# Chunk-2 normalised activations: a DMA transpose added to the ScalarE evacuation step, with its own semaphore

A Trainium2 kernel in raw Bass for eight cores, reviewed for correctness before it was run.

## The reference

~~~python
import numpy as np
import jax
import jax.numpy as jnp
def _softmax(x, axis=-1):
    return jax.nn.softmax(x, axis=axis)
def _gelu(x):
    return jax.nn.gelu(x, approximate=True)
def _silu(x):
    return jax.nn.silu(x)
def _sigmoid(x):
    return jax.nn.sigmoid(x)
def _layernorm(x, axis=-1, eps=1e-5):
    m = jnp.mean(x, axis=axis, keepdims=True)
    v = jnp.var(x, axis=axis, keepdims=True)
    return (x - m) / jnp.sqrt(v + eps)
def _scatter_add(tgt, idx, src, axis=0):
    return tgt.at[idx].add(src)
def _segment_sum(src, seg, n):
    return jax.ops.segment_sum(src, seg, n)
kernel_name = 'mk_prb_d1_jaxref_1024_92bada'
def setup_inputs(seed: int = 0):
    np.random.seed(seed)
    _w = jnp.asarray
    def _L0_attn_setup():
        import jax, jax.numpy as jnp
        import numpy as np
        import math
        NEG_INF = -1e+38
        def wkv_scan(w, u, k, v):
            B, T, C = k.shape
            def step(carry, kv_t):
                a, b, pp = carry
                kt, vt = kv_t
                ww = u + kt
                q = jnp.maximum(pp, ww)
                e1 = jnp.exp(pp - q)
                e2 = jnp.exp(ww - q)
                y = (e1 * a + e2 * vt) / (e1 * b + e2)
                ww2 = pp + w
                q2 = jnp.maximum(ww2, kt)
                e1b = jnp.exp(ww2 - q2)
                e2b = jnp.exp(kt - q2)
                return ((e1b * a + e2b * vt, e1b * b + e2b, q2), y)
            init = (jnp.zeros((B, C), k.dtype), jnp.zeros((B, C), k.dtype), jnp.full((B, C), NEG_INF, k.dtype))
            kT = jnp.swapaxes(k, 0, 1)
            vT = jnp.swapaxes(v, 0, 1)
            _, ys = jax.lax.scan(step, init, (kT, vT))
            return jnp.swapaxes(ys, 0, 1)
        key = jax.random.key(seed)
        B, T, C = (16, 1024, 1024)
        k1, k2, k3, k4 = jax.random.split(key, 4)
        x = jax.random.normal(k1, (B, T, C), dtype=jnp.float32)
        scale = 0.02
        Wk = jax.random.normal(k2, (C, C), dtype=jnp.float32) * scale
        Wr = jax.random.normal(k3, (C, C), dtype=jnp.float32) * scale
        Wo = jax.random.normal(k4, (C, C), dtype=jnp.float32) * scale
        h = np.arange(C, dtype=np.float64)
        decay_speed = -5.0 + 8.0 * (h / (C - 1)) ** (0.7 + 1.3 * 1)
        zigzag = ((np.arange(C) + 1) % 3 - 1) * 0.5
        time_first = np.ones(C) * math.log(0.3) + zigzag
        return {'x': x, 'Wk': Wk, 'Wr': Wr, 'Wo': Wo, 'time_decay': jnp.asarray(decay_speed, dtype=jnp.float32), 'time_first': jnp.asarray(time_first, dtype=jnp.float32)}
    _L0_attn_in = _L0_attn_setup()
    def _L0_ffn_setup():
        import jax, jax.numpy as jnp
        import numpy as np
        DIM = 1024
        HIDDEN = 3072
        SCALE = 1.0 / 127.0
        def _dequant(w_int, dtype):
            return w_int.astype(dtype) * jnp.asarray(SCALE, dtype)
        key = jax.random.key(seed)
        k_x, k_g, k_u, k_d = jax.random.split(key, 4)
        x = jax.random.normal(k_x, (4, 2048, DIM), dtype=jnp.float32)
        w_gate = jax.random.randint(k_g, (HIDDEN, DIM), -127, 128, dtype=jnp.int32)
        w_up = jax.random.randint(k_u, (HIDDEN, DIM), -127, 128, dtype=jnp.int32)
        w_down = jax.random.randint(k_d, (DIM, HIDDEN), -127, 128, dtype=jnp.int32)
        return {'x': x, 'w_gate': w_gate, 'w_up': w_up, 'w_down': w_down}
    _L0_ffn_in = _L0_ffn_setup()
    _d = {
        "L0_attn_x": _L0_attn_in["x"],
        "L0_attn_Wk": _L0_attn_in["Wk"],
        "L0_attn_Wr": _L0_attn_in["Wr"],
        "L0_attn_Wo": _L0_attn_in["Wo"],
        "L0_attn_time_decay": _L0_attn_in["time_decay"],
        "L0_attn_time_first": _L0_attn_in["time_first"],
        "L0_ffn_w_gate": _L0_ffn_in["w_gate"],
        "L0_ffn_w_up": _L0_ffn_in["w_up"],
        "L0_ffn_w_down": _L0_ffn_in["w_down"],
    }
    _x0 = _d["L0_attn_x"]
    _d["L0_attn_x"] = jax.random.normal(jax.random.fold_in(jax.random.key(seed), 1), (8, 4096, 1024), dtype=_x0.dtype)
    del _x0
    return _d
def reference(L0_attn_x, L0_attn_Wk, L0_attn_Wr, L0_attn_Wo, L0_attn_time_decay, L0_attn_time_first, L0_ffn_w_gate, L0_ffn_w_up, L0_ffn_w_down):
    def _L0_attn_ref(x, Wk, Wr, Wo, time_decay, time_first):
        import jax, jax.numpy as jnp
        import numpy as np
        import math
        NEG_INF = -1e+38
        def wkv_scan(w, u, k, v):
            B, T, C = k.shape
            def step(carry, kv_t):
                a, b, pp = carry
                kt, vt = kv_t
                ww = u + kt
                q = jnp.maximum(pp, ww)
                e1 = jnp.exp(pp - q)
                e2 = jnp.exp(ww - q)
                y = (e1 * a + e2 * vt) / (e1 * b + e2)
                ww2 = pp + w
                q2 = jnp.maximum(ww2, kt)
                e1b = jnp.exp(ww2 - q2)
                e2b = jnp.exp(kt - q2)
                return ((e1b * a + e2b * vt, e1b * b + e2b, q2), y)
            init = (jnp.zeros((B, C), k.dtype), jnp.zeros((B, C), k.dtype), jnp.full((B, C), NEG_INF, k.dtype))
            kT = jnp.swapaxes(k, 0, 1)
            vT = jnp.swapaxes(v, 0, 1)
            _, ys = jax.lax.scan(step, init, (kT, vT))
            return jnp.swapaxes(ys, 0, 1)
        k = jnp.einsum('btc,hc->bth', x, Wk)
        r = jnp.einsum('btc,hc->bth', x, Wr)
        v = r
        w = -jnp.exp(time_decay)
        y = wkv_scan(w, time_first, k, v)
        out = jax.nn.sigmoid(r) * y
        return jnp.einsum('bth,ch->btc', out, Wo)
    def _L0_ffn_ref(x, w_gate, w_up, w_down):
        import jax, jax.numpy as jnp
        import numpy as np
        DIM = 1024
        HIDDEN = 3072
        SCALE = 1.0 / 127.0
        def _dequant(w_int, dtype):
            return w_int.astype(dtype) * jnp.asarray(SCALE, dtype)
        wg = _dequant(w_gate, x.dtype)
        wu = _dequant(w_up, x.dtype)
        wd = _dequant(w_down, x.dtype)
        gate = jnp.einsum('bsd,hd->bsh', x, wg)
        up = jnp.einsum('bsd,hd->bsh', x, wu)
        h = jax.nn.silu(gate) * up
        return jnp.einsum('bsh,dh->bsd', h, wd)
    x = L0_attn_x
    xn = _layernorm(x, axis=-1)
    x = x + _L0_attn_ref(xn, L0_attn_Wk, L0_attn_Wr, L0_attn_Wo, L0_attn_time_decay, L0_attn_time_first) + _L0_ffn_ref(xn, L0_ffn_w_gate, L0_ffn_w_up, L0_ffn_w_down)
    return x
~~~

## The kernel before

This version passed the check below.

~~~python
import numpy as np
import concourse.bass as bass
import concourse.mybir as mybir
from concourse.bass_utils import run_bass_kernel_spmd
from contextlib import ExitStack
F32 = mybir.dt.float32
BF16 = mybir.dt.bfloat16
I32 = mybir.dt.int32
Act = mybir.ActivationFunctionType
Alu = mybir.AluOpType
AX = mybir.AxisListType.X
NCORE = 8
T = 4096
C = 1024
HID = 3072
D = 128
TC = 512
NCH = T // TC
G = C // D
HG = HID // D
NT = TC // D
R = 4
NX = 4
NXR = 4
NM_INIT = 1.0e30
EPS = 1e-5
GU = [(0, 0), (0, 1), (0, 2), (1, 0), (1, 1), (1, 2)]
for g0 in range(1, G):
    GU += [(0, 3 * g0), (1, 3 * g0), (0, 3 * g0 + 1), (1, 3 * g0 + 1), (0, 3 * g0 + 2), (1, 3 * g0 + 2)]
GU += [(c0, h0) for c0 in range(2, NCH) for h0 in range(HG)]
KR = [(s0 % 2, s0 // 2) for s0 in range(2 * G)] + [(c0, g0) for c0 in range(2, NCH) for g0 in range(G)]
SLOTS = [("tr", l0) for l0 in range(NT)]
SLOTS += [("gu", 0), ("tr", 4), ("gu", 1), ("tr", 5), ("gu", 2), ("tr", 6), ("tr", 7), ("kr", 0)]
for s0 in range(1, 2 * G):
    SLOTS += [("gu", 3 * s0), ("gu", 3 * s0 + 1), ("gu", 3 * s0 + 2), ("kr", s0)]
for c0 in range(NCH):
    if c0 >= 2:
        SLOTS += [("gu", HG * c0 + h0) for h0 in range(HG)]
    for g0 in range(G):
        if 1 <= c0 < NCH - 1:
            SLOTS.append(("kr", G * (c0 + 1) + g0))
        if c0 + 2 < NCH and g0 % 2 == 1:
            SLOTS.append(("tr", NT * (c0 + 2) + g0 // 2))
SLOT_AT = {u: q for q, u in enumerate(SLOTS)}
RING = []
RING_AT = {}
RING_END = []
for kind0, i0 in SLOTS:
    if kind0 == "tr":
        continue
    c0, row0 = GU[i0] if kind0 == "gu" else KR[i0]
    use0 = 0 if c0 < 2 else c0 - 1
    if (kind0, row0, use0) not in RING:
        RING.append((kind0, row0, use0))
        RING_END.append(0)
    n0 = RING.index((kind0, row0, use0))
    RING_AT[(kind0, i0)] = n0
    RING_END[n0] = i0 + 1
NU = len(RING)
NS = HG + G
def build_nc():
    nc = bass.Bass("TRN2", target_bir_lowering=False)
    x_hbm = nc.dram_tensor("x_tm", [T, C], F32, kind="ExternalInput").ap()
    gu_hbm = nc.dram_tensor("w_gu", [HG, D, 2048], I32, kind="ExternalInput").ap()
    kr_hbm = nc.dram_tensor("w_kr", [G, D, 2048], F32, kind="ExternalInput").ap()
    wd_hbm = nc.dram_tensor("w_dn", [D, 2, HG * 512], I32, kind="ExternalInput").ap()
    wo_hbm = nc.dram_tensor("w_o", [D, 2, G * 512], F32, kind="ExternalInput").ap()
    td_hbm = nc.dram_tensor("td_in", [D, G], F32, kind="ExternalInput").ap()
    tf_hbm = nc.dram_tensor("tf_in", [D, G], F32, kind="ExternalInput").ap()
    out_hbm = nc.dram_tensor("out_tm", [T, C], F32, kind="ExternalOutput").ap()
    gu_bfd = nc.dram_tensor("gu_bfd", [HG, D, 2048], BF16, kind="Internal").ap()
    kr_bfd = nc.dram_tensor("kr_bfd", [G, D, 2048], BF16, kind="Internal").ap()
    es = ExitStack()
    with es:
        sem = {}
        names = ["io_td", "io_tf", "s_etd", "v_w", "s_ew", "g_id", "v_c",
                 "t_tr", "t_g", "t_u", "t_k", "t_r", "t_out",
                 "s_sil", "s_rstd", "s_xt", "s_ev", "s_es", "s_ek", "s_rec",
                 "v_bn", "v_nb", "v_ev", "v_nm", "v_h", "v_zA", "v_den", "v_op", "v_add"]
        names += [f"ldc{i}" for i in range(R)] + [f"ldb{i}" for i in range(R)] + [f"wb{i}" for i in range(R)]
        names += [f"xl{i}" for i in range(NX)] + [f"xa{i}" for i in range(NX)]
        names += [f"xr{i}" for i in range(NXR)] + [f"st{i}" for i in range(NXR)]
        names += [f"wd{i}" for i in range(8)] + ["wo0", "wo1"]
        for name in names:
            sem[name] = es.enter_context(nc.semaphore(name))
        def sb(name, shape, dt):
            return es.enter_context(nc.sbuf_tensor(name, shape, dt)).ap()
        tdt = sb("tdt", [D, G], F32)
        tft = sb("tft", [D, G], F32)
        etd = sb("etd", [D, G], F32)
        wv = sb("wv", [D, G], F32)
        ewv = sb("ewv", [D, G], F32)
        euv = sb("euv", [D, G], F32)
        eps_t = sb("eps_t", [D, 1], F32)
        nm = [sb(f"nm{i}", [D, G], F32) for i in range(2)]
        esb = sb("esb", [D, G], F32)
        kmax = sb("kmax", [D, G], F32)
        stt = sb("stt", [D, G, 2], F32)
        bnst = [sb(f"bnst{i}", [D, 12], F32) for i in range(2)]
        mv = [sb(f"mv{i}", [D, 2], F32) for i in range(2)]
        lnv = [sb(f"lnv{i}", [D, 1], F32) for i in range(2)]
        rstd = [sb(f"rstd{i}", [D, 1], F32) for i in range(2)]
        nbias = [sb(f"nbias{i}", [D, 1], F32) for i in range(2)]
        ones_t = sb("ones_t", [D, D], BF16)
        ident = sb("ident", [D, D], BF16)
        wd_bf = sb("wd_bf", [D, 2, HG * 512], BF16)
        wo_bf = sb("wo_bf", [D, 2, G * 512], BF16)
        ring = [sb(f"ring{i}", [D, 2048], BF16) for i in range(R)]
        h_act = [sb(f"h_act{i}", [D, HG * TC], BF16) for i in range(2)]
        outp = [sb(f"outp{i}", [D, G * TC], BF16) for i in range(2)]
        xn = [sb(f"xn{i}", [D, G, TC], BF16) for i in range(2)]
        x_buf = [sb(f"x_buf{i}", [D, C], F32) for i in range(NX)]
        xt = [sb(f"xt{i}", [D, C], BF16) for i in range(2)]
        xres = [sb(f"xres{i}", [D, 512], F32) for i in range(NXR)]
        silu = [sb(f"silu{i}", [D, TC], F32) for i in range(3)]
        ek = sb("ek", [D, TC], F32)
        enr = sb("enr", [D, TC], F32)
        zA = sb("zA", [D, TC], F32)
        den = sb("den", [D, TC], F32)
        SAB = sb("SAB", [D, 2, TC + 4], F32)
        pair = [[es.enter_context(nc.psum_tensor(f"ps{i}_{m}", [D, 512], F32)).ap() for m in range(2)]
                for i in range(3)]
        ps_o = [es.enter_context(nc.psum_tensor(f"ps_o{i}", [D, 512], F32)).ap() for i in range(2)]
        x_first = wd_bf[:, 1, 0:2 * NX * C].bitcast(F32)
        def bank(kind, idx, m):
            return pair[SLOT_AT[(kind, idx)] % 3][m]
        def x_tile(l):
            return x_first[:, (l - NX) * C:(l - NX + 1) * C] if NX <= l < 2 * NX else x_buf[l % NX]
        def x_landed(l):
            if NX <= l < 2 * NX:
                return sem[f"xa{l - NX}"], 16
            return sem[f"xl{l % NX}"], 16 * max(1, l // NX)
        def loaded(n):
            if n < NS:
                return sem[f"ldc{n % R}"], 16 * (n // R + 1)
            return sem[f"ldb{n % R}"], 16 * ((n - NS) // R + 1)
        def unit_done(n):
            return sem["t_u" if RING[n][0] == "gu" else "t_r"], RING_END[n]
        def wb_done(n):
            return sem[f"wb{n % R}"], 16 * (n // R + 1)
        def out_rows(i):
            c, j = i // 8, i % 8
            t0 = c * TC + (j % NT) * D
            return t0, (j // NT) * 512
        with nc.Block() as blk:
            @blk.sync
            def _(sy):
                def x_load(l):
                    if l >= 2 * NX:
                        sy.wait_ge(sem["s_xt"], l - NX + 1 if l >= 3 * NX else l - 2 * NX + 1)
                    sy.dma_start(out=x_tile(l),
                                 in_=x_hbm[l * D:(l + 1) * D, :]).then_inc(x_landed(l)[0], 16)
                def res_load(i):
                    t0, c0 = out_rows(i)
                    if i >= NXR:
                        sy.wait_ge(sem[f"st{i % NXR}"], 16 * (i // NXR))
                    sy.dma_start(out=xres[i % NXR],
                                 in_=x_hbm[t0:t0 + D, c0:c0 + 512]).then_inc(sem[f"xr{i % NXR}"], 16)
                def out_store(i):
                    t0, c0 = out_rows(i)
                    sy.wait_ge(sem["v_add"], i + 1)
                    sy.dma_start(out=out_hbm[t0:t0 + D, c0:c0 + 512],
                                 in_=xres[i % NXR]).then_inc(sem[f"st{i % NXR}"], 16)
                    if i + 3 < 8 * NCH:
                        res_load(i + 3)
                for l in range(2 * NX):
                    x_load(l)
                sy.dma_start(out=tdt, in_=td_hbm).then_inc(sem["io_td"], 16)
                sy.dma_start(out=tft, in_=tf_hbm).then_inc(sem["io_tf"], 16)
                for i in range(3):
                    res_load(i)
                for n in range(NU + R):
                    if n < NU:
                        kind, row, use = RING[n]
                        scr = gu_bfd if kind == "gu" else kr_bfd
                        if use == 0:
                            sy.wait_ge(*loaded(n))
                            sy.dma_start(out=scr[row], in_=ring[n % R]).then_inc(sem[f"wb{n % R}"], 16)
                            if 12 <= n < 12 + 2 * NX and n % 2 == 0:
                                x_load(2 * NX + n // 2 - 6)
                        else:
                            sy.wait_ge(*unit_done(n - R))
                            if n - R < NS:
                                sy.wait_ge(*wb_done(n - R))
                            if use == 1:
                                sy.wait_ge(*wb_done(RING.index((kind, row, 0))))
                            sy.dma_start(out=ring[n % R], in_=scr[row]).then_inc(sem[f"ldb{n % R}"], 16)
                    m = n - R
                    if m == NS - 1:
                        for i in range(7):
                            out_store(i)
                    if m < NS:
                        continue
                    kind, row, use = RING[m]
                    c = use + 1
                    if kind == "kr":
                        if row >= 1 or c == 2:
                            out_store(8 * (c - 1) + row - 1)
                        if c == 2 and row == 0:
                            x_load(NT * (c + 1))
                        if c + 1 < NCH and row in (0, 2, 4):
                            x_load(NT * (c + 1) + row // 2 + 1)
                    else:
                        if row == 1:
                            out_store(8 * (c - 1) + 7)
                        if row == 20 and c + 2 < NCH:
                            x_load(NT * (c + 2))
                for i in range(8 * (NCH - 1), 8 * NCH):
                    out_store(i)
                for i in range(NXR):
                    sy.wait_ge(sem[f"st{i}"], 16 * len(range(i, 8 * NCH, NXR)))
            @blk.gpsimd
            def _(gp):
                def wd_block(hg):
                    gp.dma_start(out=wd_bf[:, 0, hg * 512:(hg + 1) * 512],
                                 in_=wd_hbm[:, 0, hg * 512:(hg + 1) * 512]).then_inc(sem[f"wd{hg // 6}"], 16)
                def wo_block(k):
                    gp.dma_start(out=wo_bf[:, 0, k * 1024:(k + 1) * 1024],
                                 in_=wo_hbm[:, 0, k * 1024:(k + 1) * 1024]).then_inc(sem["wo0"], 16)
                def wd_second(k):
                    gp.dma_start(out=wd_bf[:, 1, k * 3072:(k + 1) * 3072],
                                 in_=wd_hbm[:, 1, k * 3072:(k + 1) * 3072]).then_inc(sem[f"wd{4 + k}"], 16)
                def wo_second():
                    gp.dma_start(out=wo_bf[:, 1, :], in_=wo_hbm[:, 1, :]).then_inc(sem["wo1"], 16)
                gp.wait_ge(sem["v_c"], 1)
                gp.affine_select(out=ident, in_=ones_t, pattern=[[1, D]], base=0, channel_multiplier=-1,
                                 compare_op=Alu.is_equal, fill=0.0).then_inc(sem["g_id"], 1)
                gp.wait_ge(sem["xl3"], 16)
                for n in range(NS):
                    if n >= R:
                        gp.wait_ge(*unit_done(n - R))
                        gp.wait_ge(*wb_done(n - R))
                    kind, row, use = RING[n]
                    src = gu_hbm if kind == "gu" else kr_hbm
                    gp.dma_start(out=ring[n % R], in_=src[row]).then_inc(sem[f"ldc{n % R}"], 16)
                    if 4 <= n < 4 + HG:
                        wd_block(n - 4)
                    if n >= NS - 4:
                        wo_block(n - NS + 4)
                gp.wait_ge(sem["s_xt"], 2 * NX)
                for k in range(4):
                    wd_second(k)
                wo_second()
            @blk.tensor
            def _(te):
                def acquire(kind, idx):
                    q = SLOT_AT[(kind, idx)]
                    if q < 3:
                        return
                    pk, pi = SLOTS[q - 3]
                    if pk == "gu":
                        te.wait_ge(sem["v_h"], pi + 1)
                    elif pk == "kr":
                        te.wait_ge(sem["v_zA"], pi + 1)
                    else:
                        te.wait_ge(sem["s_ev"], pi + 1)
                        te.wait_ge(sem["v_ev"], pi + 1)
                def tr(l):
                    acquire("tr", l)
                    te.wait_ge(sem["s_xt"], l + 1)
                    for cb in range(G):
                        ins = te.matmul(bank("tr", l, cb // 4)[:, (cb % 4) * D:(cb % 4 + 1) * D],
                                        xt[l % 2][:, cb * D:(cb + 1) * D], ident, start=True, stop=True)
                    ins.then_inc(sem["t_tr"], 1)
                def xn_ready(c):
                    te.wait_ge(sem["s_ev"], NT * (c + 1))
                    te.wait_ge(sem["v_ev"], NT * (c + 1))
                def proj(kind, idx, c, done_a, done_b):
                    acquire(kind, idx)
                    n = RING_AT[(kind, idx)]
                    w = ring[n % R]
                    te.wait_ge(*loaded(n))
                    for gc in range(G):
                        ins = te.matmul(bank(kind, idx, 0), w[:, gc * D:(gc + 1) * D], xn[c % 2][:, gc, :],
                                        start=(gc == 0), stop=(gc == G - 1))
                    ins.then_inc(sem[done_a], 1)
                    for gc in range(G):
                        ins = te.matmul(bank(kind, idx, 1), w[:, C + gc * D:C + (gc + 1) * D], xn[c % 2][:, gc, :],
                                        start=(gc == 0), stop=(gc == G - 1))
                    ins.then_inc(sem[done_b], 1)
                def out_unit(i):
                    c, j = i // 8, i % 8
                    half, tt = j // NT, j % NT
                    if i >= 2:
                        te.wait_ge(sem["v_add"], i - 1)
                    for hg in range(HG):
                        if c == 0 and tt == 0 and hg % 6 == 0:
                            te.wait_ge(sem[f"wd{4 * half + hg // 6}"], 16 if half else 96)
                        if j == 0 and hg in (0, HG - 1):
                            te.wait_ge(sem["v_h"], HG * max(c + 1, 2) - (1 if hg == 0 else 0))
                        te.matmul(ps_o[i % 2], h_act[c % 2][:, hg * TC + tt * D:hg * TC + (tt + 1) * D],
                                  wd_bf[:, half, hg * 512:(hg + 1) * 512], start=(hg == 0), stop=False)
                    if c == 0 and tt == 0:
                        te.wait_ge(sem[f"wo{half}"], 16 if half else 64)
                    if j == 0:
                        te.wait_ge(sem["v_op"], G * (c + 1) if c else 2 * G - 1)
                    for g in range(G):
                        ins = te.matmul(ps_o[i % 2], outp[c % 2][:, g * TC + tt * D:g * TC + (tt + 1) * D],
                                        wo_bf[:, half, g * 512:(g + 1) * 512], start=False, stop=(g == G - 1))
                    ins.then_inc(sem["t_out"], 1)
                te.wait_ge(sem["g_id"], 1)
                for l in range(NT):
                    tr(l)
                xn_ready(0)
                proj("gu", 0, 0, "t_g", "t_u")
                tr(4)
                proj("gu", 1, 0, "t_g", "t_u")
                tr(5)
                proj("gu", 2, 0, "t_g", "t_u")
                tr(6)
                tr(7)
                proj("kr", 0, 0, "t_k", "t_r")
                xn_ready(1)
                for s in range(1, 2 * G):
                    for i in range(3 * s, 3 * s + 3):
                        proj("gu", i, GU[i][0], "t_g", "t_u")
                    proj("kr", s, KR[s][0], "t_k", "t_r")
                for c in range(NCH):
                    if c >= 2:
                        for hg in range(HG):
                            proj("gu", HG * c + hg, c, "t_g", "t_u")
                    if 1 <= c < NCH - 1:
                        xn_ready(c + 1)
                    for g in range(G):
                        if 1 <= c < NCH - 1:
                            proj("kr", G * (c + 1) + g, c + 1, "t_k", "t_r")
                        if c + 2 < NCH and g % 2 == 1:
                            tr(NT * (c + 2) + g // 2)
                        out_unit(8 * c + g)
            @blk.scalar
            def _(sc):
                def ln_rstd(l):
                    sc.wait_ge(sem["v_bn"], l + 1)
                    sc.activation(out=lnv[l % 2], in_=mv[l % 2][:, 1:2], func=Act.Ln, bias=eps_t)
                    sc.drain()
                    sc.activation(out=rstd[l % 2], in_=lnv[l % 2], func=Act.Exp,
                                  scale=-0.5).then_inc(sem["s_rstd"], 1)
                def ln_xt(l):
                    if l >= 2:
                        sc.wait_ge(sem["t_tr"], l - 1)
                    sc.wait_ge(sem["v_nb"], l + 1)
                    sc.activation(out=xt[l % 2], in_=x_tile(l), func=Act.Identity,
                                  bias=nbias[l % 2], scale=rstd[l % 2]).then_inc(sem["s_xt"], 1)
                def ln_ev(l):
                    c, t = l // NT, l % NT
                    sc.wait_ge(sem["t_tr"], l + 1)
                    sc.copy(out=xn[c % 2][:, 0:4, t * D:(t + 1) * D],
                            in_=bank("tr", l, 0).rearrange("p (k t) -> p k t", t=D)).then_inc(sem["s_ev"], 1)
                def att_rec(a):
                    sc.wait_ge(sem["v_den"], a + 1)
                    sc.activation(out=den, in_=den, func=Act.Ln)
                    sc.drain()
                    sc.activation(out=den, in_=den, func=Act.Exp, scale=-1.0).then_inc(sem["s_rec"], 1)
                def att_exp(a):
                    c, g = KR[a]
                    sc.wait_ge(sem["v_nm"], a + 1)
                    sc.activation(out=esb[:, g:g + 1], in_=nm[(c + 1) % 2][:, g:g + 1], func=Act.Exp,
                                  bias=nm[c % 2][:, g:g + 1], scale=-1.0).then_inc(sem["s_es"], 1)
                    sc.activation(out=ek, in_=bank("kr", a, 0), func=Act.Exp, bias=nm[c % 2][:, g:g + 1])
                    sc.wait_ge(sem["t_r"], a + 1)
                    sc.activation(out=enr, in_=bank("kr", a, 1), func=Act.Exp,
                                  scale=-1.0).then_inc(sem["s_ek"], 1)
                def gate(i):
                    if i >= 3:
                        sc.wait_ge(sem["v_h"], i - 2)
                    sc.wait_ge(sem["t_g"], i + 1)
                    sc.activation(out=silu[i % 3], in_=bank("gu", i, 0), func=Act.Silu,
                                  scale=1.0 / 127.0).then_inc(sem["s_sil"], 1)
                sc.wait_ge(sem["v_c"], 1)
                ln_rstd(0)
                ln_rstd(1)
                ln_xt(0)
                ln_rstd(2)
                ln_xt(1)
                ln_ev(0)
                ln_rstd(3)
                ln_xt(2)
                ln_ev(1)
                ln_rstd(4)
                ln_xt(3)
                ln_ev(2)
                ln_rstd(5)
                ln_xt(4)
                ln_ev(3)
                ln_rstd(6)
                ln_xt(5)
                ln_rstd(7)
                sc.wait_ge(sem["io_td"], 16)
                sc.activation(out=etd, in_=tdt, func=Act.Exp).then_inc(sem["s_etd"], 1)
                sc.wait_ge(sem["v_w"], 1)
                sc.activation(out=ewv, in_=wv, func=Act.Exp)
                sc.wait_ge(sem["io_tf"], 16)
                sc.activation(out=euv, in_=tft, func=Act.Exp).then_inc(sem["s_ew"], 1)
                gate(0)
                ln_ev(4)
                ln_xt(6)
                gate(1)
                ln_ev(5)
                ln_xt(7)
                gate(2)
                ln_ev(6)
                ln_ev(7)
                att_exp(0)
                for s in range(1, 2 * G):
                    for i in range(3 * s, 3 * s + 3):
                        gate(i)
                    att_rec(s - 1)
                    att_exp(s)
                att_rec(2 * G - 1)
                for c in range(NCH):
                    if c >= 2:
                        att_rec(G * (c + 1) - 1)
                        for hg in range(HG):
                            gate(HG * c + hg)
                    for g in range(G):
                        a = G * (c + 1) + g
                        l = NT * (c + 2) + g // 2
                        if 1 <= c < NCH - 1 and g >= 1:
                            att_rec(a - 1)
                        if c + 2 < NCH and g % 2 == 0:
                            ln_rstd(l)
                        if 1 <= c < NCH - 1:
                            att_exp(a)
                        if c + 2 < NCH and g % 2 == 0:
                            ln_xt(l)
                        if c + 2 < NCH and g % 2 == 1:
                            ln_ev(l)
            @blk.vector
            def _(ve):
                def ln_bn(l):
                    ve.wait_ge(*x_landed(l))
                    for k in range(2):
                        ve.bn_stats(out=bnst[l % 2][:, 6 * k:6 * k + 6],
                                    in_=x_tile(l)[:, 512 * k:512 * (k + 1)])
                    ve.drain()
                    ve.bn_aggr(out=mv[l % 2], in_=bnst[l % 2]).then_inc(sem["v_bn"], 1)
                def ln_nb(l):
                    ve.wait_ge(sem["s_rstd"], l + 1)
                    if l >= 2:
                        ve.wait_ge(sem["s_xt"], l - 1)
                    ve.scalar_tensor_tensor(out=nbias[l % 2], in0=mv[l % 2][:, 0:1], scalar=-1.0,
                                            in1=rstd[l % 2], op0=Alu.mult, op1=Alu.mult).then_inc(sem["v_nb"], 1)
                def ln_ev(l):
                    c, t = l // NT, l % NT
                    ve.wait_ge(sem["t_tr"], l + 1)
                    ve.tensor_copy(xn[c % 2][:, 4:8, t * D:(t + 1) * D],
                                   bank("tr", l, 1).rearrange("p (k t) -> p k t", t=D)).then_inc(sem["v_ev"], 1)
                def att_max(a):
                    c, g = KR[a]
                    ve.wait_ge(sem["t_k"], a + 1)
                    ve.reduce_max(kmax[:, g:g + 1], bank("kr", a, 0), axis=AX)
                    ve.drain()
                    ve.scalar_tensor_tensor(out=nm[c % 2][:, g:g + 1], in0=kmax[:, g:g + 1], scalar=-1.0,
                                            in1=nm[(c + 1) % 2][:, g:g + 1],
                                            op0=Alu.mult, op1=Alu.min).then_inc(sem["v_nm"], 1)
                def att_scan(a):
                    g = KR[a][1]
                    ve.wait_ge(sem["s_es"], a + 1)
                    ve.drain()
                    ve.tensor_scalar_mul(SAB[:, :, 0], stt[:, g, :], esb[:, g:g + 1])
                    ve.wait_ge(sem["s_ek"], a + 1)
                    ve.tensor_mul(zA, ek, bank("kr", a, 1)).then_inc(sem["v_zA"], 1)
                    ve.drain()
                    ve.tensor_tensor_scan(out=SAB[:, 0, 1:TC + 1], data0=ewv[:, g:g + 1].to_broadcast([D, TC]),
                                          data1=zA, initial=SAB[:, 0, 0:1], op0=Alu.mult, op1=Alu.add)
                    ve.tensor_tensor_scan(out=SAB[:, 1, 1:TC + 1], data0=ewv[:, g:g + 1].to_broadcast([D, TC]),
                                          data1=ek, initial=SAB[:, 1, 0:1], op0=Alu.mult, op1=Alu.add)
                def att_den(a):
                    g = KR[a][1]
                    ve.drain()
                    ve.scalar_tensor_tensor(out=den, in0=ek, scalar=euv[:, g:g + 1], in1=SAB[:, 1, 0:TC],
                                            op0=Alu.mult, op1=Alu.add)
                    ve.scalar_tensor_tensor(out=zA, in0=zA, scalar=euv[:, g:g + 1], in1=SAB[:, 0, 0:TC],
                                            op0=Alu.mult, op1=Alu.add)
                    ve.tensor_copy(stt[:, g, :], SAB[:, :, TC])
                    ve.drain()
                    ve.scalar_tensor_tensor(out=den, in0=enr, scalar=1.0, in1=den,
                                            op0=Alu.add, op1=Alu.mult).then_inc(sem["v_den"], 1)
                def att_out(a):
                    c, g = KR[a]
                    ve.wait_ge(sem["s_rec"], a + 1)
                    ve.tensor_mul(outp[c % 2][:, g * TC:(g + 1) * TC], zA, den).then_inc(sem["v_op"], 1)
                def ffn_h(i):
                    c, hg = GU[i]
                    ve.wait_ge(sem["s_sil"], i + 1)
                    ve.wait_ge(sem["t_u"], i + 1)
                    ve.scalar_tensor_tensor(out=h_act[c % 2][:, hg * TC:(hg + 1) * TC], in0=bank("gu", i, 1),
                                            scalar=1.0 / (127.0 * 127.0), in1=silu[i % 3],
                                            op0=Alu.mult, op1=Alu.mult).then_inc(sem["v_h"], 1)
                def res_add(i):
                    ve.wait_ge(sem[f"xr{i % NXR}"], 16 * (i // NXR + 1))
                    ve.wait_ge(sem["t_out"], i + 1)
                    ve.tensor_add(xres[i % NXR], xres[i % NXR], ps_o[i % 2]).then_inc(sem["v_add"], 1)
                ve.memset(ones_t, 1.0)
                ve.memset(eps_t, EPS)
                ve.memset(nm[1], NM_INIT)
                ve.memset(stt, 0.0).then_inc(sem["v_c"], 1)
                ln_bn(0)
                ln_bn(1)
                ln_nb(0)
                ln_bn(2)
                ln_nb(1)
                ln_ev(0)
                ln_bn(3)
                ln_nb(2)
                ln_ev(1)
                ln_bn(4)
                ln_nb(3)
                ln_ev(2)
                ln_bn(5)
                ln_nb(4)
                ln_ev(3)
                ln_bn(6)
                ln_nb(5)
                ln_bn(7)
                ln_nb(6)
                ve.wait_ge(sem["s_etd"], 1)
                ve.tensor_scalar_mul(wv, etd, -1.0).then_inc(sem["v_w"], 1)
                ln_nb(7)
                ve.wait_ge(sem["s_ew"], 1)
                ffn_h(0)
                ln_ev(4)
                ffn_h(1)
                ln_ev(5)
                ffn_h(2)
                ln_ev(6)
                ln_ev(7)
                att_max(0)
                for s in range(1, 2 * G):
                    att_scan(s - 1)
                    ffn_h(3 * s)
                    att_den(s - 1)
                    ffn_h(3 * s + 1)
                    ffn_h(3 * s + 2)
                    att_max(s)
                    att_out(s - 1)
                att_scan(2 * G - 1)
                att_den(2 * G - 1)
                att_out(2 * G - 1)
                for c in range(NCH):
                    if c >= 1:
                        res_add(8 * c - 1)
                    if c >= 2:
                        att_out(G * (c + 1) - 1)
                        for hg in range(HG):
                            ffn_h(HG * c + hg)
                    for g in range(G):
                        a = G * (c + 1) + g
                        l = NT * (c + 2) + g // 2
                        if c + 2 < NCH and g % 2 == 0:
                            ln_bn(l)
                        if 1 <= c < NCH - 1:
                            att_max(a)
                        if g >= 1:
                            res_add(8 * c + g - 1)
                        if 1 <= c < NCH - 1 and g >= 1:
                            att_out(a - 1)
                        if c + 2 < NCH and g % 2 == 0:
                            ln_nb(l)
                        if 1 <= c < NCH - 1:
                            att_scan(a)
                            att_den(a)
                        if c + 2 < NCH and g % 2 == 1:
                            ln_ev(l)
                res_add(8 * NCH - 1)
    return nc
def kernel(L0_attn_x, L0_attn_Wk, L0_attn_Wr, L0_attn_Wo,
           L0_attn_time_decay, L0_attn_time_first,
           L0_ffn_w_gate, L0_ffn_w_up, L0_ffn_w_down):
    x = np.asarray(L0_attn_x, dtype=np.float32)
    def cols(w, n):
        return np.asarray(w).reshape(n, D, G, D).transpose(0, 3, 2, 1)
    def rows(w, n):
        return np.asarray(w).reshape(2, 512, n, D).transpose(3, 0, 2, 1).reshape(D, 2, n * 512)
    w_kr = np.ascontiguousarray(np.stack([cols(L0_attn_Wk, G), cols(L0_attn_Wr, G)], axis=2)
                                .reshape(G, D, 2048).astype(np.float32))
    w_gu = np.ascontiguousarray(np.stack([cols(L0_ffn_w_gate, HG), cols(L0_ffn_w_up, HG)], axis=2)
                                .reshape(HG, D, 2048).astype(np.int32))
    w_dn = np.ascontiguousarray(rows(L0_ffn_w_down, HG).astype(np.int32))
    w_o = np.ascontiguousarray(rows(L0_attn_Wo, G).astype(np.float32))
    td = np.ascontiguousarray(np.asarray(L0_attn_time_decay, dtype=np.float32).reshape(G, D).T)
    tf = np.ascontiguousarray(np.asarray(L0_attn_time_first, dtype=np.float32).reshape(G, D).T)
    nc = build_nc()
    in_maps = []
    for b in range(NCORE):
        in_maps.append({
            "x_tm": np.ascontiguousarray(x[b]),
            "w_gu": w_gu, "w_kr": w_kr, "w_dn": w_dn, "w_o": w_o,
            "td_in": td, "tf_in": tf,
        })
    res = run_bass_kernel_spmd(nc, in_maps, core_ids=list(range(NCORE)))
    out = np.stack([np.asarray(r["out_tm"]) for r in res.results])
    return out
~~~

## The change

For token tile 8, the first tile of chunk 2, the ScalarE queue also builds the transposed activation block by a crossbar DMA transpose from `xt` straight into `xn`, beside the TensorE identity-matmul path. The DMA is issued once the transposed tile is signalled by `t_tr` and `xt` is confirmed written through `s_xt`. A new semaphore `dt` holds ScalarE until the transfer has landed, after which the usual PSUM evacuation of its half proceeds.

~~~diff
--- before.py
+++ after.py
@@ -75,9 +75,9 @@
         sem = {}
         names = ["io_td", "io_tf", "s_etd", "v_w", "s_ew", "g_id", "v_c",
                  "t_tr", "t_g", "t_u", "t_k", "t_r", "t_out",
                  "s_sil", "s_rstd", "s_xt", "s_ev", "s_es", "s_ek", "s_rec",
-                 "v_bn", "v_nb", "v_ev", "v_nm", "v_h", "v_zA", "v_den", "v_op", "v_add"]
+                 "v_bn", "v_nb", "v_ev", "v_nm", "v_h", "v_zA", "v_den", "v_op", "v_add", "dt"]
         names += [f"ldc{i}" for i in range(R)] + [f"ldb{i}" for i in range(R)] + [f"wb{i}" for i in range(R)]
         names += [f"xl{i}" for i in range(NX)] + [f"xa{i}" for i in range(NX)]
         names += [f"xr{i}" for i in range(NXR)] + [f"st{i}" for i in range(NXR)]
         names += [f"wd{i}" for i in range(8)] + ["wo0", "wo1"]
@@ -343,8 +343,12 @@
                                   bias=nbias[l % 2], scale=rstd[l % 2]).then_inc(sem["s_xt"], 1)
                 def ln_ev(l):
                     c, t = l // NT, l % NT
                     sc.wait_ge(sem["t_tr"], l + 1)
+                    if l == 8:
+                        sc.wait_ge(sem["s_xt"], l + 1)
+                        sc.dma_start(out=xn[c % 2][:, :, t * D:(t + 1) * D], in_=xt[l % 2], transpose=True).then_inc(sem["dt"], 16)
+                        sc.wait_ge(sem["dt"], 16)
                     sc.copy(out=xn[c % 2][:, 0:4, t * D:(t + 1) * D],
                             in_=bank("tr", l, 0).rearrange("p (k t) -> p k t", t=D)).then_inc(sem["s_ev"], 1)
                 def att_rec(a):
                     sc.wait_ge(sem["v_den"], a + 1)
~~~

## The check

The check is the build for the chip, then a run in the instruction-level simulator with its race detector on. The run must end, and the outputs must be finite and agree with the reference within bounds. The ways it can end:

A. it passes
B. a data race: two accesses to the same memory (SBUF, PSUM or DRAM) that nothing orders, a PSUM bank conflict among them
C. a semaphore race: a wait that different increments can meet, or an increment or clear that is not ordered with a wait and can change what the wait sees
D. deadlock or hang: instructions wait on each other for ever, whether the build finds the cycle, the simulator stops, or the run times out
E. NaN or inf turns up in an output or on the way
F. wrong values: finite, but they differ from the reference by more than the check allows
G. a read of memory that was never written or still holds another tile's data, or an access out of bounds
H. the build refuses the kernel: no space, an operand or instruction that the hardware rules do not allow, or a check of the builder such as low-precision accumulation
I. the chip stops the program with an error

## The review, before the run

**What runs.** The branch fires once. For `l == 8`, c = 2 and t = 0, so the destination is `xn[0][:, :, 0:128]`: all eight 128-column blocks on all partitions. The source is `xt[0]`, [128, 1024] bf16. ScalarE reaches it in the tail loop at c = 0, g = 1.

**Writers of `xn[0][:, :, 0:128]`.** There are now three.
- ScalarE's `sc.copy` writes blocks 0:4. It follows `sc.wait_ge(sem["dt"], 16)`, so it is ordered after the DMA.
- The DMA writes blocks 0:8.
- VectorE's `ln_ev(8)` writes `xn[c % 2][:, 4:8, t * D:(t + 1) * D]`.

VectorE's only wait there is `ve.wait_ge(sem["t_tr"], l + 1)`, that is `t_tr >= 9`. The DMA's issue is gated by the same value, plus `s_xt >= 9`, which was already met before `tr(8)` could run. Both writers are therefore released by one event, the last matmul of `tr(8)`.

**Search for an indirect order.** VectorE at c = 0 runs `ln_bn(8)`, `ln_nb(8)`, `res_add(0)`, `ln_ev(8)`.
- `res_add(0)` waits for `t_out >= 1`. `out_unit(0)` precedes `tr(8)` on TensorE, so that says nothing about the DMA.
- No VectorE instruction before `ln_ev(8)` waits on `dt` or on `s_ev`.
- The next ScalarE-to-VectorE signal after the DMA is `s_rstd` from `ln_rstd(9)`, consumed by `ln_nb(9)`. That comes after VectorE's write.
- In the other direction, ScalarE does not wait on `v_ev` before issuing.

So blocks 4:8 receive two unordered writes. The DMA has roughly 2 µs of fixed cost, per the Trainium skill's "DMA: Bandwidth & Descriptors". The VectorE copy is 512 elements per partition and starts at about the same time, so the overlap is likely in practice too. If the transpose has the intended layout, both writers carry identical bf16 values, because a matmul with identity is exact. A value comparison would then not notice, but a race detector does not look at values.

**Readers of `xn[0]`.** Chunk 2 projections go through `xn_ready(2)`, which waits for `s_ev >= 12` and `v_ev >= 12`. `s_ev` for tile 8 follows `dt`, so the reads are ordered after all three writers. The chunk 0 projections that read the old contents all precede `tr(8)` on TensorE, so `t_tr >= 9` covers them.

**`xt[0]`.** `ln_xt(8)` writes it, and `s_xt >= l + 1` = 9 covers that write's completion before the DMA reads. `ln_xt(10)` overwrites it later on ScalarE, after the `dt` wait. Safe.

**Semaphores.** `dt` has one increment of 16 and one wait of 16. Nothing else uses it. The kernel goes from 67 to 68 semaphores.

**Hang.** The `s_xt` wait is met by an earlier instruction of the same engine, and the DMA depends on nothing that ScalarE still owes. No cycle.

**Transpose rules.** The dtype is 2-byte, the partition count is 128, the destination is SBUF and 32-byte aligned, and ACT is an HWDGE issuer. It is the only transposing stream, so the two-stream corruption does not apply. The doubtful point is whether the builder accepts a 2-D [128, 1024] source with a 3-D [128, 8, 128] destination. The natural reading is `out[p, k, t] = in[t, 128k + p]`, which matches `xn`. If only a plain swapped 2-D shape is allowed, the build stops first.

**PSUM and numerics.** Banks and slots are unchanged; the `tr` banks are still released through `s_ev` and `v_ev`. ScalarE is delayed by one DMA round trip, which is harmless.

**Least trusted place.** The DMA destination `xn[c % 2][:, :, t * D:(t + 1) * D]` covers VectorE's half as well as ScalarE's.

A 6%, B 63%, C 1%, D 2%, E 1%, F 3%, G 1%, H 22%, I 1%.

Forecast: B

## The result

The version failed with a data race.

~~~text
RaceCondition: Single-core race (core 0)
WRITE(xn0) without proper synchronization with prior op WRITE(xn0) which is DVE instruction #275, but this WRITE is only synchronized with DVE instructions through #273. The current op is SDMA packets on HWDGE queue of Activation (qActDynamicHW) engines 0,1,2,3,4,5,6,7,8,9,10,11,12,13,14,15 (#0 on engine 0).
Prior Instruction I-10101 : DVE TensorCopy out=[dt.bfloat16@xn0_set+2048:[[4096, 128], [512, 4], [1, 128]]] in=[dt.float32@ps0_1_set:[[512, 128], [1, 512]]]  update:S[v_ev]++1
Current Instruction I-8464 : ACT DmaTransposeAnt out=[dt.bfloat16@xn0_set:[[4096, 128], [512, 8], [1, 128]]] in=[dt.bfloat16@xt0_set:[[1024, 128], [1, 1024]]] tile_src_rows=16 tile_src_cols=128  update:S[dt]+=16
~~~

## The repair

A later version passed the same check. Against the failing version:

~~~diff
--- before.py
+++ after.py
@@ -39,8 +39,6 @@
     for g0 in range(G):
         if 1 <= c0 < NCH - 1:
             SLOTS.append(("kr", G * (c0 + 1) + g0))
-        if c0 + 2 < NCH and g0 % 2 == 1:
-            SLOTS.append(("tr", NT * (c0 + 2) + g0 // 2))
 SLOT_AT = {u: q for q, u in enumerate(SLOTS)}
 RING = []
 RING_AT = {}
@@ -76,11 +74,11 @@
         names = ["io_td", "io_tf", "s_etd", "v_w", "s_ew", "g_id", "v_c",
                  "t_tr", "t_g", "t_u", "t_k", "t_r", "t_out",
                  "s_sil", "s_rstd", "s_xt", "s_ev", "s_es", "s_ek", "s_rec",
-                 "v_bn", "v_nb", "v_ev", "v_nm", "v_h", "v_zA", "v_den", "v_op", "v_add", "dt"]
+                 "v_bn", "v_nb", "v_ev", "v_nm", "v_h", "v_zA", "v_den", "v_op", "v_add"]
         names += [f"ldc{i}" for i in range(R)] + [f"ldb{i}" for i in range(R)] + [f"wb{i}" for i in range(R)]
         names += [f"xl{i}" for i in range(NX)] + [f"xa{i}" for i in range(NX)]
         names += [f"xr{i}" for i in range(NXR)] + [f"st{i}" for i in range(NXR)]
-        names += [f"wd{i}" for i in range(8)] + ["wo0", "wo1"]
+        names += [f"wd{i}" for i in range(8)] + ["wo0", "wo1", "xd0", "xd1"]
         for name in names:
             sem[name] = es.enter_context(nc.semaphore(name))
         def sb(name, shape, dt):
@@ -263,8 +261,12 @@
                                         xt[l % 2][:, cb * D:(cb + 1) * D], ident, start=True, stop=True)
                     ins.then_inc(sem["t_tr"], 1)
                 def xn_ready(c):
-                    te.wait_ge(sem["s_ev"], NT * (c + 1))
-                    te.wait_ge(sem["v_ev"], NT * (c + 1))
+                    if c < 2:
+                        te.wait_ge(sem["s_ev"], NT * (c + 1))
+                        te.wait_ge(sem["v_ev"], NT * (c + 1))
+                    else:
+                        for i in range(2):
+                            te.wait_ge(sem[f"xd{i}"], 32 * (c - 1))
                 def proj(kind, idx, c, done_a, done_b):
                     acquire(kind, idx)
                     n = RING_AT[(kind, idx)]
@@ -324,8 +326,6 @@
                     for g in range(G):
                         if 1 <= c < NCH - 1:
                             proj("kr", G * (c + 1) + g, c + 1, "t_k", "t_r")
-                        if c + 2 < NCH and g % 2 == 1:
-                            tr(NT * (c + 2) + g // 2)
                         out_unit(8 * c + g)
             @blk.scalar
             def _(sc):
@@ -336,18 +336,25 @@
                     sc.activation(out=rstd[l % 2], in_=lnv[l % 2], func=Act.Exp,
                                   scale=-0.5).then_inc(sem["s_rstd"], 1)
                 def ln_xt(l):
-                    if l >= 2:
+                    if l >= 2 * NT + 2:
+                        sc.wait_ge(sem[f"xd{l % 2}"], 16 * (l // 2 - NT))
+                    elif l >= 2:
                         sc.wait_ge(sem["t_tr"], l - 1)
                     sc.wait_ge(sem["v_nb"], l + 1)
                     sc.activation(out=xt[l % 2], in_=x_tile(l), func=Act.Identity,
                                   bias=nbias[l % 2], scale=rstd[l % 2]).then_inc(sem["s_xt"], 1)
+                def ln_flip(l):
+                    c, t = l // NT, l % NT
+                    sc.wait_ge(sem["s_xt"], l + 1)
+                    if t == 0:
+                        sc.wait_ge(sem["t_u"], HG * (c - 1) if c > 2 else 2 * HG)
+                        if c == 2:
+                            sc.wait_ge(sem["t_r"], 2 * G - 1)
+                    sc.dma_start(out=xn[c % 2][:, :, t * D:(t + 1) * D], in_=xt[l % 2],
+                                 transpose=True).then_inc(sem[f"xd{l % 2}"], 16)
                 def ln_ev(l):
                     c, t = l // NT, l % NT
                     sc.wait_ge(sem["t_tr"], l + 1)
-                    if l == 8:
-                        sc.wait_ge(sem["s_xt"], l + 1)
-                        sc.dma_start(out=xn[c % 2][:, :, t * D:(t + 1) * D], in_=xt[l % 2], transpose=True).then_inc(sem["dt"], 16)
-                        sc.wait_ge(sem["dt"], 16)
                     sc.copy(out=xn[c % 2][:, 0:4, t * D:(t + 1) * D],
                             in_=bank("tr", l, 0).rearrange("p (k t) -> p k t", t=D)).then_inc(sem["s_ev"], 1)
                 def att_rec(a):
@@ -428,7 +435,7 @@
                         if c + 2 < NCH and g % 2 == 0:
                             ln_xt(l)
                         if c + 2 < NCH and g % 2 == 1:
-                            ln_ev(l)
+                            ln_flip(l)
             @blk.vector
             def _(ve):
                 def ln_bn(l):
@@ -564,8 +571,6 @@
                         if 1 <= c < NCH - 1:
                             att_scan(a)
                             att_den(a)
-                        if c + 2 < NCH and g % 2 == 1:
-                            ln_ev(l)
                 res_add(8 * NCH - 1)
     return nc
 def kernel(L0_attn_x, L0_attn_Wk, L0_attn_Wr, L0_attn_Wo,
~~~

## Which parts matter

Each of these was run through the same check:

- only the part of the repair at lines 344 to 350 (from `def ln_ev(l):`) of the failing version: passed the check

## Why

**Fault.** For tile 8 two writers fill the same bytes and nothing orders them. The added line on ScalarE's queue issues a DMA with `out=xn[c % 2][:, :, t * D:(t + 1) * D]`. With c = 2 and t = 0 that is columns 0 to 127 of all eight blocks of `xn[0]`. VectorE's own `ln_ev(8)` still copies PSUM into `xn[c % 2][:, 4:8, t * D:(t + 1) * D]`, which is blocks 4 to 7 of the same slice.

**What each side waits for.** The one wait in VectorE's `ln_ev(8)` is `ve.wait_ge(sem["t_tr"], l + 1)`, that is `t_tr` at 9. The DMA is issued after the same `t_tr` at 9 and `s_xt` at 9. The added `sc.wait_ge(sem["dt"], 16)` holds only ScalarE, so it orders the DMA before ScalarE's copy of blocks 0 to 3 and does nothing for VectorE's copy.

**The numbers in the message.** Count VectorE instructions from 1, leaving out waits and drains.
- Up to the tail loop: 4 memsets, 24 for the eight `ln_bn`, 8 `ln_nb`, 8 `ln_ev`, 1 for `wv`, 48 `ffn_h`, 32 for `att_max`, 64 for `att_scan`, 64 for `att_den` and 16 `att_out`. The sum is 269.
- In the tail loop at c = 0, `ln_bn(8)` takes 270 to 272, `ln_nb(8)` is 273, `res_add(0)` is 274 and `ln_ev(8)` is 275.

So #275 is VectorE's copy for tile 8, and #273 is `ln_nb(8)`. ScalarE knows of #273 because `ln_xt(8)` waited for `v_nb` at 9. It learns nothing later from VectorE before it issues the DMA.

The offset 2048 in the message is block 4 times 512. The source `ps0_1` fits as well: `("tr", 8)` is slot 72, and 72 % 3 is 0. In the simulated order VectorE's write came first and the DMA's write was the one reported.

**What cures it.** The run of lines 344 to 350 alone passed. Those lines hold `ln_ev`, and the effective change there is the removal of `if l == 8:` and the three lines under it. The new `ln_flip` stands beside them; if that part includes it, nothing calls it, because its call is in another hunk. The DMA is gone, so each byte of the slice again has one writer. This cures the race by removing the second writer. What remains is the earlier kernel with an unused `dt`.

**The rest of the repair.** It is not needed for this check. It carries the transpose idea through from chunk 2 onward. It deletes the TensorE transposes of the tail loop and their slots. It calls `ln_flip` in place of ScalarE's `ln_ev`, and it drops VectorE's `ln_ev(l)` from the tail loop. `xd0` and `xd1` gate both the reuse of `xt` and `xn_ready`, and waits on `t_u` and `t_r` come before `xn` is overwritten. There the DMA stays and the engine copies go, which leaves one writer per byte as well.

**Not settled.** Keeping both writers and adding a wait for `dt` at 16 in VectorE's `ln_ev(8)` before its copy should order the pair; this was not run. The DMA's data would then be overwritten in full by the two copies. Whether the failing version's final values would have been right is not shown, since the race stopped the run.

## On a chip

The missing order holds on a chip too: the DMA may land before, during or after VectorE's copy, which does not wait for `dt`. Damage to the numbers looks unlikely from the code: an identity matmul and a transpose give the same bf16 values, the full repair's pass supports the transposed layout, and `xn_ready(2)` waits for `s_ev`, which follows `dt`. This rests on the code and the repair's run; no chip run is shown.

## The review in hindsight

The review named the fault and its letter. The step that decided it was listing every writer of `xn[0][:, :, 0:128]`, noting "VectorE's only wait there is `ve.wait_ge(sem["t_tr"], l + 1)`", and then looking for an indirect order in both directions. Its sequence `ln_bn(8)`, `ln_nb(8)`, `res_add(0)`, `ln_ev(8)` agrees with the #273 and #275 of the message.

It did not work out how far ScalarE's knowledge of VectorE reached. The wait on `v_nb` at 9 in `ln_xt(8)` gives that directly. Its main open doubt, whether the builder takes a 2-D source with a 3-D destination, was closed by the run: the message shows the transpose built with exactly those patterns.

## What to carry to other kernels

When a new writer is added to a buffer that several engines fill in parts, list every existing writer of the whole destination slice, not only the one on the issuing engine. A completion wait on one engine does not by itself order the transfer for another engine; for each other engine that touches the bytes, check which of its own waits leads back to the completion. Waiting for the same semaphore value does not order two instructions on different queues with each other. If the new path replaces an old one, remove the old writers in the same change and rework the waits that counted their signals, as the full repair did.
